# A change to a kernel

A Trainium2 kernel in Tile. Each change is traced through the code before it is run; then its result is given, and at the end why.

## The kernel

This version passes the check below. Parts that the changes do not touch are left out, as marked.

~~~python
from contextlib import ExitStack
from itertools import chain
import concourse.bass as bass
import concourse.tile as tile
from concourse import mybir
from concourse.masks import make_identity
from concourse._compat import with_exitstack
F32 = mybir.dt.float32
HALF = mybir.dt.float32r
I32 = mybir.dt.int32
AF = mybir.ActivationFunctionType
ALU = mybir.AluOpType
AX = mybir.AxisListType
PSUM = bass.MemoryType.PSUM
DRAM = bass.MemoryType.DRAM
P = 128
EPS = 1e-5
ROUND = 12582912.0
LOG2E = 1.4426950408889634
LN2_HI = 0.693359375
LN2_LO = -2.12194440e-4
TWO_OVER_PI = 0.6366197723675814
# ... lines 23 to 25 left out
N_MOD = 10
SHIFT_A, SCALE_A, GATE_A, SHIFT_F, SCALE_F, GATE_F, SCALE_C, SHIFT_C, GAMMA, BETA = range(N_MOD)
V_D, V_B1, V_B2, V_LNG, V_LNB, V_BQ, V_BK, V_BV, V_BP = 40, 44, 60, 64, 68, 72, 76, 80, 84
V_LRE, V_LIM, V_STEP = 88, 89, 90
N_VECS = 91
# ... lines 31 to 52 left out
):
    nc = tc.nc
    NB, L, D = x.shape
    KC = D // P
    CH = 512
    TT = CH // P
    NCH = L // CH
    FC = w1.shape[1] // P
    NH, HD = 16, 32
    NG = D // P
    NKT = L // P
    NQ = L // CH
    const = ctx.enter_context(tc.tile_pool(name="const", bufs=1))
    small = ctx.enter_context(tc.tile_pool(name="small", bufs=2))
    dpool = ctx.enter_context(tc.tile_pool(name="dpool", bufs=1, space=DRAM))
    vec = const.tile([P, N_VECS], F32, name="vec")
    nc.sync.dma_start(vec, vecs)
    cond = const.tile([P, KC, NB], F32, name="cond")
    nc.sync.dma_start(cond, condT.rearrange("(k p) b -> p k b", p=P))
    ident = const.tile([P, P], F32, name="ident")
    make_identity(nc, ident)
    mod = const.tile([P, N_MOD, KC, NB], F32, name="mod")
    u_scale = const.tile([P, KC, NB], F32, name="u_scale")
    z_scale = const.tile([P, KC, NB], F32, name="z_scale")
    z_shift = const.tile([P, KC, NB], F32, name="z_shift")
    gate_b2 = const.tile([P, KC, NB], F32, name="gate_b2")
    s_scale = const.tile([P, KC, NB], F32, name="s_scale")
    s_shift = const.tile([P, KC, NB], F32, name="s_shift")
    x2 = [dpool.tile([L, D], F32, name=f"x2_{b}") for b in range(NB)]
    kd = [dpool.tile([2, D, L], F32, name=f"kd_{b}") for b in range(NB)]
    qd = [dpool.tile([2, D, L], F32, name=f"qd_{b}") for b in range(NB)]
    vd = [dpool.tile([L, D], F32, name=f"vd_{b}") for b in range(NB)]
    od = [dpool.tile([D, L], F32, name=f"od_{b}") for b in range(NB)]
    sd = [dpool.tile([NH, L], F32, name=f"sd_{b}") for b in range(NB)]
    invd = [dpool.tile([NH, L], F32, name=f"invd_{b}") for b in range(NB)]
    def per_feature(at):
        return vec[:, at : at + KC].unsqueeze(2).to_broadcast([P, KC, NB])
    def rsqrt(v, y, n):
        nc.vector.tensor_scalar(
            y.bitcast(I32), v.bitcast(I32), -0.5, float(0x5F3759DF), ALU.mult, ALU.add
        )
        for _ in range(3):
            a = small.tile([P, n], F32, name="rs_a", tag=f"rs_a{n}")
            nc.vector.tensor_mul(a, y, y)
            b = small.tile([P, n], F32, name="rs_b", tag=f"rs_b{n}")
            nc.vector.tensor_mul(b, a, v)
            c = small.tile([P, n], F32, name="rs_c", tag=f"rs_c{n}")
            nc.vector.tensor_scalar(c, b, -0.5, 1.5, ALU.mult, ALU.add)
            nc.vector.tensor_mul(y, y, c)
    def ln_stats(src, n, mean, rstd):
        mv = small.tile([P, n, 2], F32, name="ln_mv", tag=f"ln_mv{n}")
        for t in range(n):
            st = small.tile([P, 6], F32, name="ln_st", tag="ln_st", bufs=4)
            nc.vector.bn_stats(st, src[:, t, :])
            nc.vector.bn_aggr(mv[:, t, :], st)
        v = small.tile([P, n], F32, name="ln_v", tag=f"ln_v{n}")
        nc.vector.tensor_scalar(v, mv[:, :, 1], EPS, None, ALU.add)
        nc.vector.tensor_copy(mean, mv[:, :, 0])
        rsqrt(v, rstd, n)
    def normalise(dst, src, mean, rstd, t):
        nc.vector.tensor_scalar(
            dst, src, mean[:, t : t + 1], rstd[:, t : t + 1], ALU.subtract, ALU.mult
        )
    def to_features(dst, xn, scale, shift, b, psum, tag):
        for k in range(KC):
            pt = psum.tile([P, CH], F32, name="pt_tf", tag=tag)
            for t in range(TT):
                nc.tensor.transpose(pt[:, t * P : (t + 1) * P], xn[:, t, k * P : (k + 1) * P], ident)
            nc.scalar.activation(
                dst[:, k, :], pt, AF.Identity,
                bias=shift[:, k, b : b + 1], scale=scale[:, k, b : b + 1],
            )
    def halves(hi, lo, psum, bias):
        nc.scalar.activation(hi, psum, AF.Identity, bias=bias, scale=1.0)
        nc.vector.scalar_tensor_tensor(lo, psum, bias, hi.bitcast(F32), ALU.add, ALU.subtract)
    def along_rows(dst, cols, psum, tag):
        pt = psum.tile([P, CH], F32, name="pt_ar", tag=tag)
        for k in range(KC):
            nc.tensor.matmul(
                pt[:, k * P : (k + 1) * P], cols[k].to_broadcast([P, P]), ident,
                start=True, stop=True,
            )
        nc.scalar.copy(dst, pt)
    with ExitStack() as one:
        xpool = one.enter_context(tc.tile_pool(name="xpool", bufs=3))
        xnp = one.enter_context(tc.tile_pool(name="xnp", bufs=1))
        wts = one.enter_context(tc.tile_pool(name="wts", bufs=1))
        s5c = one.enter_context(tc.tile_pool(name="s5c", bufs=1))
        gates = one.enter_context(tc.tile_pool(name="gates", bufs=1))
        feat = one.enter_context(tc.tile_pool(name="feat", bufs=1))
        s5w = one.enter_context(tc.tile_pool(name="s5w", bufs=1))
        work = one.enter_context(tc.tile_pool(name="work", bufs=2))
        ps = one.enter_context(tc.tile_pool(name="ps", bufs=2, space=PSUM))
        def load_x(b, c):
            xt = xpool.tile([P, TT, D], F32, name=f"x_{b}_{c}", tag="x")
            nc.sync.dma_start(xt, x[b, c * CH : (c + 1) * CH, :].rearrange("(t p) d -> p t d", p=P))
            return xt
# ... lines 150 to 152 left out
        for m, (src, at) in enumerate(sources):
            wm = feat.tile([P, KC, D], F32, name="wm", tag=("zT", "hT", "uT")[m % 3])
            nc.sync.dma_start(wm, src[:, at : at + D].rearrange("(k p) f -> p k f", p=P))
            pm = ps.tile([P, CH], F32, name="pm", tag="ps")
            for k in range(KC):
                nc.tensor.matmul(pm[:NB, :], cond[:, k, :], wm[:, k, :], start=k == 0, stop=k == KC - 1)
            row = s5w.tile([NB, D], F32, name="row", tag=f"m{m % 2}")
            nc.scalar.copy(row, pm[:NB, :])
            pr = ps.tile([P, CH], F32, name="pr", tag="ps")
# ... lines 162 to 169 left out
        tmp = small.tile([P, KC, NB], F32, name="zs")
# ... lines 171 to 178 left out
        def col(name):
            return s5c.tile([P, 1], F32, name=name)
        def ts(dst, a, s1, s2, op0, op1=None):
            if op1 is None:
                nc.vector.tensor_scalar(dst, a, s1, None, op0)
            else:
                nc.vector.tensor_scalar(dst, a, s1, s2, op0, op1)
        def stt(dst, a, s, b, op0, op1):
            nc.vector.scalar_tensor_tensor(dst, a, s, b, op0, op1)
        def poly(dst, r, cs):
            ts(dst, r, cs[-1], None, ALU.mult)
            for c in reversed(cs[1:-1]):
                stt(dst, dst, c, r, ALU.add, ALU.mult)
            ts(dst, dst, cs[0], None, ALU.add)
        def exp_full(dst, a, n):
            q, k, r = col(f"{n}q"), col(f"{n}k"), col(f"{n}r")
            ts(q, a, 88.0, -87.0, ALU.min, ALU.max)
            ts(k, q, LOG2E, ROUND, ALU.mult, ALU.add)
            ts(k, k, ROUND, None, ALU.subtract)
            stt(r, k, -LN2_HI, q, ALU.mult, ALU.add)
            stt(r, k, -LN2_LO, r, ALU.mult, ALU.add)
            poly(dst, r, [1.0, 1.0, 1 / 2, 1 / 6, 1 / 24, 1 / 120, 1 / 720, 1 / 5040])
            e = s5c.tile([P, 1], I32, name=f"{n}e")
            ts(e, k, 127.0, 8388608.0, ALU.add, ALU.mult)
            nc.vector.tensor_mul(dst, dst, e.bitcast(F32))
# ... lines 204 to 229 left out
        t_re = s5c.tile([P, CH], F32, name="t_re")
        t_im = s5c.tile([P, CH], F32, name="t_im")
# ... lines 232 to 241 left out
        while n < CH:
            ta = s5c.tile([P, CH // 2], F32, name="ta")
            tb = s5c.tile([P, CH // 2], F32, name="tb")
# ... lines 245 to 267 left out
        bT_re = s5c.tile([P, KC, P], F32, name="bT_re")
        bT_im = s5c.tile([P, KC, P], F32, name="bT_im")
        c2_re = s5c.tile([P, D], F32, name="c2_re")
        c2_im = s5c.tile([P, D], F32, name="c2_im")
        diag_d = s5c.tile([P, KC, P], F32, name="diag_d")
        br = s5w.tile([P, D], F32, name="br", tag="m2")
        bi = s5w.tile([P, D], F32, name="bi", tag="m3")
# ... lines 275 to 278 left out
        bb_re = s5w.tile([P, D], F32, name="bb_re", tag="m4")
        bb_im = s5w.tile([P, D], F32, name="bb_im", tag="m5")
# ... lines 281 to 284 left out
        for dst, src in ((bT_re, bb_re), (bT_im, bb_im)):
            pb = ps.tile([P, CH], F32, name="pb", tag="ps")
# ... lines 287 to 293 left out
        w1_sb = wts.tile([P, KC, FC * P], F32, name="w1_sb")
        w2_sb = wts.tile([P, FC, D], F32, name="w2_sb")
# ... lines 296 to 304 left out
        for name, src in (("wk", w_kT), ("wq", w_qT), ("wv", w_vT)):
            w = wts.tile([P, KC, D], F32, name=name)
# ... lines 307 to 309 left out
        bv_row = wts.tile([P, D], F32, name="bv_row")
        along_rows(bv_row, [vec[:, V_BV + k : V_BV + k + 1] for k in range(KC)], ps, "ps")
        bp_row = wts.tile([P, D], F32, name="bp_row")
        along_rows(bp_row, [vec[:, V_BP + k : V_BP + k + 1] for k in range(KC)], ps, "ps")
        gate = {}
        last = {}
        def batch_gates(b):
            made = []
            for name, cols in (("gate_a", mod[:, GATE_A]), ("gate_f", mod[:, GATE_F]), ("gb2", gate_b2)):
                g = gates.tile([P, D], F32, name=f"{name}_{b}", tag=name)
                along_rows(g, [cols[:, k, b : b + 1] for k in range(KC)], ps, "ps")
                made.append(g)
            gate[b] = made
        def state_space(b, c):
            xc = xt[b, c]
            mean = small.tile([P, TT], F32, name="mean")
            rstd = small.tile([P, TT], F32, name="rstd")
            ln_stats(xc, TT, mean, rstd)
            xn = xnp.tile([P, TT, D], F32, name="xn")
# ... lines 329 to 331 left out
            uT = feat.tile([P, KC, CH], F32, name="uT")
# ... lines 333 to 335 left out
            for w in (bT_re, bT_im):
                pu = ps.tile([P, CH], F32, name="pu", tag="ps")
# ... lines 338 to 340 left out
            m = [s5w.tile([P, CH], F32, name=f"m{i}") for i in range(6)]
# ... lines 342 to 352 left out
            h_re = s5w.tile([P, CH], F32, name="h_re")
            h_im = s5w.tile([P, CH], F32, name="h_im")
# ... lines 355 to 360 left out
            for i, h in enumerate((h_re, h_im)):
                keep = small.tile([P, 1], F32, name=f"last{i}")
                nc.vector.tensor_copy(keep, h[:, CH - 1 : CH])
                last[b, i] = keep
            yield
            for t in range(TT):
                cols = slice(t * P, (t + 1) * P)
                pa = ps.tile([P, CH], F32, name="pa", tag="ps")
                nc.tensor.matmul(pa, h_re[:, cols], c2_re, start=True, stop=False)
                nc.tensor.matmul(pa, h_im[:, cols], c2_im, start=False, stop=False)
                for k in range(KC):
                    nc.tensor.matmul(
                        pa[:, k * P : (k + 1) * P], uT[:, k, cols], diag_d[:, k, :],
                        start=False, stop=k == KC - 1,
                    )
                g = work.tile([P, D], F32, name="gated")
                nc.vector.tensor_mul(g, pa, gate[b][0])
                nc.gpsimd.tensor_tensor(xc[:, t, :], xc[:, t, :], g, ALU.add)
                if t % 2:
                    yield
        def feed_forward(b, c, beside):
            xc = xt[b, c]
            mean = small.tile([P, TT], F32, name="mean")
            rstd = small.tile([P, TT], F32, name="rstd")
            ln_stats(xc, TT, mean, rstd)
            xn = xnp.tile([P, TT, D], F32, name="xn")
            for t in range(TT):
                normalise(xn[:, t, :], xc[:, t, :], mean, rstd, t)
                nc.gpsimd.tensor_tensor(xc[:, t, :], xc[:, t, :], gate[b][2], ALU.add)
            zT = feat.tile([P, KC, CH], F32, name="zT")
            to_features(zT, xn, z_scale, z_shift, b, ps, "ps")
            po = ps.tile([P, TT, D], F32, name="po", bufs=1)
            def second(f, hid):
                for t in range(TT):
                    nc.tensor.matmul(
                        po[:, t, :], hid[:, t * P : (t + 1) * P], w2_sb[:, f, :],
                        start=f == 0, stop=f == FC - 1,
                    )
            before = None
            for f in range(FC):
                ph = ps.tile([P, CH], F32, name="ph")
                for k in range(KC):
                    nc.tensor.matmul(
                        ph, w1_sb[:, k, f * P : (f + 1) * P], zT[:, k, :], start=k == 0, stop=k == KC - 1
                    )
                hid = work.tile([P, CH], F32, name="hid", bufs=3)
                nc.scalar.activation(
                    hid, ph, AF.Gelu_apprx_tanh, bias=vec[:, V_B1 + f : V_B1 + f + 1], scale=1.0
                )
                if before is not None:
                    second(*before)
                before = (f, hid)
                next(beside, None)
            second(*before)
            for t in range(TT):
                g = work.tile([P, D], F32, name="gated")
                nc.vector.tensor_mul(g, po[:, t, :], gate[b][1])
                nc.gpsimd.tensor_tensor(xc[:, t, :], xc[:, t, :], g, ALU.add)
            for _ in beside:
                pass
        def attention_inputs(b, c):
            xc = xt.pop((b, c))
            at = slice(c * CH, (c + 1) * CH)
            mean = small.tile([P, TT], F32, name="mean")
            rstd = small.tile([P, TT], F32, name="rstd")
            ln_stats(xc, TT, mean, rstd)
            xn = xnp.tile([P, TT, D], F32, name="xn")
            for t in range(TT):
                normalise(xn[:, t, :], xc[:, t, :], mean, rstd, t)
                nc.gpsimd.tensor_tensor(xc[:, t, :], xc[:, t, :], bp_row, ALU.add)
            nc.sync.dma_start(x2[b][at, :].rearrange("(t p) d -> p t d", p=P), xc)
            yield
            hT = feat.tile([P, KC, CH], F32, name="hT")
            to_features(hT, xn, s_scale, s_shift, b, ps, "ps")
            yield
            for w, bias, dst in ((wk, V_BK, kd[b]), (wq, V_BQ, qd[b])):
                for g in range(KC):
                    pk = ps.tile([P, CH], F32, name="pk", tag="ps")
                    for k in range(KC):
                        nc.tensor.matmul(
                            pk, w[:, k, g * P : (g + 1) * P], hT[:, k, :], start=k == 0, stop=k == KC - 1
                        )
                    hi = work.tile([P, CH], HALF, name="hi")
                    lo = work.tile([P, CH], HALF, name="lo", bufs=1)
                    halves(hi, lo, pk, vec[:, bias + g : bias + g + 1])
                    nc.sync.dma_start(dst[0, g * P : (g + 1) * P, at], hi.bitcast(F32))
                    nc.sync.dma_start(dst[1, g * P : (g + 1) * P, at], lo.bitcast(F32))
                    yield
            for t in range(TT):
                pv = ps.tile([P, CH], F32, name="pv", tag="ps")
                for k in range(KC):
                    nc.tensor.matmul(
                        pv, hT[:, k, t * P : (t + 1) * P], wv[:, k, :], start=k == 0, stop=k == KC - 1
                    )
                vt = work.tile([P, D], F32, name="vt", tag="gated")
                nc.vector.tensor_add(vt, pv, bv_row)
                nc.sync.dma_start(vd[b][c * CH + t * P : c * CH + (t + 1) * P, :], vt)
                yield
        batch_gates(order[0][0])
        for _ in state_space(*order[0]):
            pass
        behind = iter(())
        for i, (b, c) in enumerate(order):
            ahead = iter(())
            if i + 1 < len(order):
                after = order[i + 1]
                xt[after] = load_x(*after)
                if after[0] not in gate:
                    batch_gates(after[0])
                ahead = state_space(*after)
            feed_forward(b, c, chain(behind, ahead))
            behind = attention_inputs(b, c)
        for _ in behind:
            pass
    NX = 10
    NY = NKT - NX
    YW = NY * P // 2
    with ExitStack() as two:
        fixed = two.enter_context(tc.tile_pool(name="fixed", bufs=1))
        kpool = two.enter_context(tc.tile_pool(name="kpool", bufs=4))
        qpool = two.enter_context(tc.tile_pool(name="qpool", bufs=4))
        ring = two.enter_context(tc.tile_pool(name="ring", bufs=21))
        ppool = two.enter_context(tc.tile_pool(name="ppool", bufs=3))
        rows = two.enter_context(tc.tile_pool(name="rows", bufs=2))
        work = two.enter_context(tc.tile_pool(name="work2", bufs=2))
        ps = two.enter_context(tc.tile_pool(name="ps2", bufs=1, space=PSUM))
        dsum = two.enter_context(tc.tile_pool(name="dsum", bufs=3, space=DRAM))
        ISQ = 1.0 / float(D) ** 0.5
        NPAIR = NH // 2
        blocks = [(b, p, c) for b in range(NB) for p in range(NPAIR) for c in range(NQ)]
        kst, qst, shifts, runs, tops = {}, {}, {}, {}, {}
        kept, probs, outs = {}, {}, {}
        wp = fixed.tile([P, KC, D], F32, name="wp")
        nc.sync.dma_start(wp, w_pT.rearrange("(k p) f -> p k f", p=P))
        nc.gpsimd.tensor_scalar(wp, wp, ISQ, None, ALU.mult)
        vst = [fixed.tile([P, NKT, 3, HD], F32, name=f"v{i}") for i in range(2)]
        for v in vst:
            nc.gpsimd.memset(v[:, :, 1, :], 1.0)
        def load_k(i):
            b, p, _ = blocks[NQ * i]
            for e in range(2):
                f = slice(HD * (2 * p + e), HD * (2 * p + e + 1))
                ks = kpool.tile([P, L], HALF, name="ks")
                for r in range(4):
                    nc.sync.dma_start(ks[32 * r : 32 * r + 32, :].bitcast(F32), kd[b][r % 2, f, :])
                kst[i, e] = ks
        def load_q(n):
            b, p, c = blocks[n]
            qs = qpool.tile([P, 2, CH], HALF, name="qs")
            for e in range(2):
                f = slice(HD * (2 * p + e), HD * (2 * p + e + 1))
                for i in range(4):
                    at = slice(32 * i, 32 * i + 32)
                    nc.sync.dma_start(qs[at, e, :].bitcast(F32), qd[b][i // 2, f, c * CH : (c + 1) * CH])
            qst[n] = qs
        def load_v(i):
            b, p, _ = blocks[NQ * i]
            for e in range(2):
                f = slice(HD * (2 * p + e), HD * (2 * p + e + 1))
                nc.sync.dma_start(vst[i % 2][:, :, 2 * e, :], vd[b][:, f].rearrange("(t p) d -> p t d", p=P))
        def raw_scores(n, kt):
            s = ps.tile([P, 2, CH], F32, name="s", bufs=2)
            for e in range(2):
                nc.tensor.matmul(
                    s[:, e, :], kst[n // NQ, e][:, kt * P : (kt + 1) * P], qst[n][:, e, :],
                    start=True, stop=True,
                )
            return s
        def keep(n, kt):
            s = raw_scores(n, kt)
            x = ring.tile([P, 2, CH], F32, name="x")
            nc.scalar.copy(x, s)
            kept[n, kt] = x
            if kt == 1:
                runs[n] = rows.tile([P, 2, CH], F32, name="run")
            if kt > 0:
                nc.vector.tensor_tensor(runs[n], s, kept[n, 0] if kt == 1 else runs[n], ALU.max)
        def across(n, e, t):
            if (e, t) == (0, 0):
                tops[n] = small.tile([P, 2 * TT, 2], F32, name="top", bufs=3)
            m = ps.tile([P, 2, CH], F32, name="m")
            for i in range(2):
                k = NX * P + i * YW
                nc.tensor.matmul(
                    m[:, i, :YW], qst[n][:, e, t * P : (t + 1) * P], kst[n // NQ, e][:, k : k + YW],
                    start=True, stop=True,
                )
            j = e * TT + t
            nc.vector.tensor_reduce(tops[n][:, j, 0:1], m[:, :, :YW], AX.XY, ALU.max, negate=True)
        def turn_run(n, e):
            pt = ps.tile([P, TT, P], F32, name="pt_run", tag="pt")
            for t in range(TT):
                nc.tensor.transpose(pt[:, t, :], runs[n][:, e, t * P : (t + 1) * P], ident)
            nc.vector.tensor_reduce(tops[n][:, e * TT : (e + 1) * TT, 1], pt, AX.X, ALU.max, negate=True)
            if e == 1:
                neg = small.tile([P, 2 * TT], F32, name="neg", bufs=3)
                nc.vector.tensor_reduce(neg, tops[n], AX.X, ALU.min)
                tops[n] = neg
                runs.pop(n)
        def spread(n):
            pt = ps.tile([P, CH], F32, name="pt_neg", tag="pt")
            nc.tensor.transpose(pt[: 2 * TT, :P], tops.pop(n), ident)
            row = small.tile([2 * TT, P], F32, name="neg_row")
            nc.scalar.copy(row, pt[: 2 * TT, :P])
            flat = dsum.tile([1, 2 * CH], F32, name="flat")
            nc.sync.dma_start(flat.rearrange("o (t p) -> (o t) p", p=P), row)
            shift = rows.tile([P, 2, CH], F32, name="shift")
            nc.sync.dma_start(shift.rearrange("p e q -> p (e q)"), flat.to_broadcast([P, 2 * CH]))
            shifts[n] = shift
        def take_off(n, kt):
            x = kept[n, kt]
            nc.gpsimd.tensor_tensor(x, x, shifts[n], ALU.add)
        def make(n, kt):
            s = raw_scores(n, kt)
            x = ppool.tile([P, 2, CH], F32, name="pT")
            nc.vector.tensor_tensor(x, s, shifts[n], ALU.add)
            kept[n, kt] = x
        def exponentials(n, kt):
            x = kept.pop((n, kt))
            nc.scalar.activation(x, x, AF.Exp)
            probs[n, kt] = x
        def weighted(n, kt, first, final):
            if first:
                outs[n] = ps.tile([P, CH], F32, name="o")
            x = probs.pop((n, kt))
            v = vst[(n // NQ) % 2]
            for e in range(2):
                nc.tensor.matmul(
                    outs[n][64 * e : 64 * e + 64, :], v[:, kt, e : e + 2, :], x[:, e, :],
                    start=first, stop=final,
                )
            if final:
                b, p, c = blocks[n]
                raw = work.tile([P, CH], F32, name="raw")
                nc.scalar.copy(raw, outs.pop(n))
                cols = slice(c * CH, (c + 1) * CH)
                for e in range(2):
                    j = 2 * p + e
                    nc.sync.dma_start(od[b][HD * j : HD * j + HD, cols], raw[96 * e : 96 * e + 32, :])
                    nc.sync.dma_start(sd[b][j : j + 1, cols], raw[32 + 32 * e : 33 + 32 * e, :])
        held, ending = {}, {}
        def last_rows(b):
            g_row = rows.tile([P, D], F32, name="g_row", bufs=1)
            along_rows(g_row, [s_scale[:, k, b : b + 1] for k in range(KC)], ps, "pt")
            t_row = rows.tile([P, D], F32, name="t_row", bufs=1)
            along_rows(t_row, [s_shift[:, k, b : b + 1] for k in range(KC)], ps, "pt")
            ending[b] = g_row, t_row
        def fetch_sums(b, c):
            sm = small.tile([P, 64], F32, name="sm")
            nc.sync.dma_start(sm, sd[b][:, c * CH : (c + 1) * CH].rearrange("h (s i) -> h s i", i=64))
            held[b, c, "sm"] = sm
        def invert(b, c):
            sm = held.pop((b, c, "sm"))
            nc.vector.reciprocal(sm, sm)
            nc.sync.dma_start(invd[b][:, c * CH : (c + 1) * CH].rearrange("h (s i) -> h s i", i=64), sm)
        def fetch(b, qt):
            at = slice(qt * P, (qt + 1) * P)
            o4 = work.tile([P, NG, P], F32, name="o4")
            nc.sync.dma_start(o4, od[b][:, at].rearrange("(g r) q -> r g q", r=P))
            by = work.tile([P, NG, P], F32, name="by")
            heads = invd[b][:, at].rearrange("(g j) q -> j g q", j=4)
            for j in range(4):
                nc.sync.dma_start(
                    by[32 * j : 32 * j + 32, :, :], heads[j : j + 1, :, :].to_broadcast([32, NG, P])
                )
            xr = work.tile([P, D], F32, name="xr")
            nc.sync.dma_start(xr, x2[b][at, :])
            nc.gpsimd.tensor_tensor(o4, o4, by, ALU.mult)
            held[b, qt] = o4, xr
        def project(b, qt):
            o4, h = held[b, qt]
            if b == NB - 1:
                py = ps.tile([P, 2, CH], F32, name="py2", tag="m")[:, 0, :]
            else:
                py = ps.tile([P, CH], F32, name="py", tag="pt")
            for g in range(NG):
                nc.tensor.matmul(py, o4[:, g, :], wp[:, g, :], start=g == 0, stop=g == NG - 1)
            nc.vector.tensor_add(h, py, h)
            st = small.tile([P, 6], F32, name="st3")
            nc.vector.bn_stats(st, h)
            mv = small.tile([P, 2], F32, name="mv3", bufs=3)
            nc.vector.bn_aggr(mv, st)
            held[b, qt] = h, mv
        def deviation(b, qt):
            h, mv = held[b, qt]
            w = ps.tile([P, 3], F32, name="dev", tag="pt")
            v, c = w[:, 0:1], w[:, 1:2]
            half = small.tile([P, 1], F32, name="half3")
            y = small.tile([P, 1], F32, name="scale3", bufs=3)
            nc.vector.tensor_scalar(v, mv[:, 1:2], EPS, None, ALU.add)
            nc.vector.tensor_scalar(half, v, -0.5, None, ALU.mult)
            nc.vector.tensor_scalar(
                y.bitcast(I32), v.bitcast(I32), -0.5, float(0x5F3759DF), ALU.mult, ALU.add
            )
            for _ in range(3):
                nc.vector.tensor_scalar(c, y, y, half, ALU.mult, ALU.mult)
                nc.vector.scalar_tensor_tensor(y, c, 1.5, y, ALU.add, ALU.mult)
            shift = small.tile([P, 1], F32, name="shift3", bufs=3)
            nc.vector.tensor_scalar(c, mv[:, 0:1], y, None, ALU.mult)
            nc.vector.tensor_scalar(shift, c, -1.0, None, ALU.mult)
            held[b, qt] = h, y, shift
        def last_norm(b, qt):
            h, scale, shift = held.pop((b, qt))
            g_row, t_row = ending[b]
            z = ps.tile([P, CH], F32, name="z", tag="pt")
            nc.scalar.activation(z, h, AF.Identity, bias=shift, scale=scale)
            y = work.tile([P, D], F32, name="y", tag="by")
            nc.vector.tensor_tensor(y, z, g_row, ALU.mult)
            nc.gpsimd.tensor_tensor(h, h, t_row, ALU.add)
            nc.gpsimd.tensor_tensor(y, y, h, ALU.add)
            nc.sync.dma_start(out[b, qt * P : (qt + 1) * P, :], y)
        AHEAD = 15
        NP = 8
        twice = (3, 7)
        keeps, m = [], 0
        for i in range(NP):
            w = 2 if i in twice else 1
            keeps.append(list(range(m, m + w)))
            m += w
        uses, kx, ky = [], 0, NX
        for i in range(NP):
            if (i + AHEAD) % NP in twice:
                uses.append([kx, kx + 1])
                kx += 2
            else:
                uses.append([kx, ky])
                kx += 1
                ky += 1
        assert m == NX and kx == NX and ky == NKT
        due = {}
        def after(j, what, *args):
            due.setdefault(j, []).append((what, args))
        N = len(blocks)
        FIRST = -AHEAD - 8
        for i in range(N // NQ):
            after(max(FIRST, NP * NQ * i - AHEAD - 12), load_k, i)
            after(max(FIRST + 3, NP * NQ * i - 9), load_v, i)
        for n in range(N):
            after(max(FIRST + 1 + n, NP * n - AHEAD - 6), load_q, n)
            after(NP * n - AHEAD + NP + 1, turn_run, n, 0)
            after(NP * n - AHEAD + NP + 3, turn_run, n, 1)
            after(NP * n - AHEAD + NP + 4, spread, n)
        for b in range(NB):
            for c in range(NQ):
                n = (b * NPAIR + NPAIR - 1) * NQ + c
                j = NP * (n + 1) + 3
                after(j, fetch_sums, b, c)
                after(j + 2, invert, b, c)
                if b == NB - 1:
                    j, gap = j + 4, 2
                else:
                    j, gap = NP * (NPAIR * NQ * (b + 1) + 2 + 4 * c), 7
                if c == 0:
                    after(j, last_rows, b)
                for t in range(TT):
                    qt = c * TT + t
                    after(j + gap * t, fetch, b, qt)
                    after(j + gap * t + 3, project, b, qt)
                    after(j + gap * t + 4, deviation, b, qt)
                    after(j + gap * t + 5, last_norm, b, qt)
        with tc.manual_schedule():
            def run_due(j):
                for what, args in due.pop(j, ()):
                    what(*args)
            def block_at(j):
                n, i = divmod(j, NP)
                return (n, i) if 0 <= n < N else (None, i)
            for j in range(FIRST, NP * N + 2):
                run_due(j)
                n, i = block_at(j + AHEAD)
                todo = list(keeps[i]) if n is not None else []
                now, k = block_at(j)
                if now is not None and uses[k][1] >= NX:
                    make(now, uses[k][1])
                if n is not None:
                    across(n, i // TT, i % TT)
                if now is not None:
                    exponentials(now, uses[k][0])
                for kt in todo:
                    keep(n, kt)
                if now is not None:
                    exponentials(now, uses[k][1])
                n, i = block_at(j + 1)
                if n is not None:
                    for kt in uses[i]:
                        if kt < NX:
                            take_off(n, kt)
                n, i = block_at(j - 1)
                if n is not None:
                    for h, kt in enumerate(uses[i]):
                        weighted(n, kt, i == 0 and h == 0, i == NP - 1 and h == 1)
            for j in sorted(due):
                run_due(j)
def kernel(**inputs):
# ... lines 755 to 758 left out
    z, o = "L0_cond_", "L1_cond_"
    def cols(v):
        return v.reshape(-1, P).T
    wqkv = a[o + "Wqkv"].reshape(16, 32, 3, 512)
    bqkv = a[o + "bqkv"].reshape(16, 32, 3)
    vecs = np.concatenate(
        [cols(a[z + "bm"]), cols(a[z + "bc"]), cols(a[o + "bg"]), cols(a[o + "bb"]),
         cols(a[z + "D_diag"]), cols(a[z + "b1"]), cols(a[z + "b2"]),
         cols(a[o + "ln_g"]), cols(a[o + "ln_b"])]
        + [cols(bqkv[:, :, i].reshape(512)) for i in range(3)]
        + [cols(a[o + "bp"]), cols(a[z + "Lam_re"]), cols(a[z + "Lam_im"]), cols(a[z + "log_step"])],
        axis=1,
    )
# ... lines 772 to 792 left out
    args = [
        nc.dram_tensor(k, v.shape, mybir.dt.from_np(v.dtype), kind="ExternalInput").ap()
        for k, v in feeds.items()
    ]
    args.append(nc.dram_tensor("out_0", a["x"].shape, F32, kind="ExternalOutput").ap())
    with tile.TileContext(nc) as tc:
        tile_s5_block_then_sln_attention(tc, *args)
    return run_bass_kernel_spmd(nc, [feeds], core_ids=[0]).results[0]["out_0"]
~~~

## The check

Each version is built for the chip and then run in the instruction-level simulator with its race detector on. The run must end, and the outputs must be finite and agree with the reference within bounds. A version can fail by a data race, a semaphore race, a deadlock, NaN or inf, wrong values, a read of memory that it has not written, or a refusal by the build. The simulator fills memory that was never written with NaN and refuses most reads of bytes that still belong to an earlier tile. Tile gives a tile its slot at its first write; tiles of one tag take their slots in the order in which the code first writes them, while other ready work may be reordered; a deadlock over slots is found when the kernel is built.

## Change 1, to the kernel above

~~~diff
--- before.py
+++ after.py
@@ -480,7 +480,7 @@
         kpool = two.enter_context(tc.tile_pool(name="kpool", bufs=4))
         qpool = two.enter_context(tc.tile_pool(name="qpool", bufs=4))
         ring = two.enter_context(tc.tile_pool(name="ring", bufs=21))
-        ppool = two.enter_context(tc.tile_pool(name="ppool", bufs=3))
+        ppool = two.enter_context(tc.tile_pool(name="ppool", bufs=2))
         rows = two.enter_context(tc.tile_pool(name="rows", bufs=2))
         work = two.enter_context(tc.tile_pool(name="work2", bufs=2))
         ps = two.enter_context(tc.tile_pool(name="ps2", bufs=1, space=PSUM))
@@ -488,8 +488,17 @@
         ISQ = 1.0 / float(D) ** 0.5
         NPAIR = NH // 2
         blocks = [(b, p, c) for b in range(NB) for p in range(NPAIR) for c in range(NQ)]
+        u, v = NPAIR - 2, NPAIR - 1
+        blocks[-2 * NQ :] = [(NB - 1, p, c) for p, c in (
+            (u, 0), (u, 1), (u, 2), (v, 0), (v, 1), (v, 2), (u, 3), (v, 3))]
+        pairs, opens = [], []
+        for n, (b, p, _) in enumerate(blocks):
+            if (b, p) not in pairs:
+                pairs.append((b, p))
+                opens.append(n)
+        pair_of = [pairs.index((b, p)) for b, p, _ in blocks]
         kst, qst, shifts, runs, tops = {}, {}, {}, {}, {}
-        kept, probs, outs = {}, {}, {}
+        kept, probs, outs, ends = {}, {}, {}, {}
         wp = fixed.tile([P, KC, D], F32, name="wp")
         nc.sync.dma_start(wp, w_pT.rearrange("(k p) f -> p k f", p=P))
         nc.gpsimd.tensor_scalar(wp, wp, ISQ, None, ALU.mult)
@@ -497,7 +506,7 @@
         for v in vst:
             nc.gpsimd.memset(v[:, :, 1, :], 1.0)
         def load_k(i):
-            b, p, _ = blocks[NQ * i]
+            b, p = pairs[i]
             for e in range(2):
                 f = slice(HD * (2 * p + e), HD * (2 * p + e + 1))
                 ks = kpool.tile([P, L], HALF, name="ks")
@@ -514,7 +523,7 @@
                     nc.sync.dma_start(qs[at, e, :].bitcast(F32), qd[b][i // 2, f, c * CH : (c + 1) * CH])
             qst[n] = qs
         def load_v(i):
-            b, p, _ = blocks[NQ * i]
+            b, p = pairs[i]
             for e in range(2):
                 f = slice(HD * (2 * p + e), HD * (2 * p + e + 1))
                 nc.sync.dma_start(vst[i % 2][:, :, 2 * e, :], vd[b][:, f].rearrange("(t p) d -> p t d", p=P))
@@ -522,7 +531,7 @@
             s = ps.tile([P, 2, CH], F32, name="s", bufs=2)
             for e in range(2):
                 nc.tensor.matmul(
-                    s[:, e, :], kst[n // NQ, e][:, kt * P : (kt + 1) * P], qst[n][:, e, :],
+                    s[:, e, :], kst[pair_of[n], e][:, kt * P : (kt + 1) * P], qst[n][:, e, :],
                     start=True, stop=True,
                 )
             return s
@@ -542,7 +551,7 @@
             for i in range(2):
                 k = NX * P + i * YW
                 nc.tensor.matmul(
-                    m[:, i, :YW], qst[n][:, e, t * P : (t + 1) * P], kst[n // NQ, e][:, k : k + YW],
+                    m[:, i, :YW], qst[n][:, e, t * P : (t + 1) * P], kst[pair_of[n], e][:, k : k + YW],
                     start=True, stop=True,
                 )
             j = e * TT + t
@@ -583,7 +592,7 @@
             if first:
                 outs[n] = ps.tile([P, CH], F32, name="o")
             x = probs.pop((n, kt))
-            v = vst[(n // NQ) % 2]
+            v = vst[pair_of[n] % 2]
             for e in range(2):
                 nc.tensor.matmul(
                     outs[n][64 * e : 64 * e + 64, :], v[:, kt, e : e + 2, :], x[:, e, :],
@@ -596,8 +605,14 @@
                 cols = slice(c * CH, (c + 1) * CH)
                 for e in range(2):
                     j = 2 * p + e
-                    nc.sync.dma_start(od[b][HD * j : HD * j + HD, cols], raw[96 * e : 96 * e + 32, :])
                     nc.sync.dma_start(sd[b][j : j + 1, cols], raw[32 + 32 * e : 33 + 32 * e, :])
+                for e in range(2):
+                    j = 2 * p + e
+                    if n == len(blocks) - 1:
+                        dst = ends["o"][1][64 + HD * e : 64 + HD * e + HD, 1, :]
+                    else:
+                        dst = od[b][HD * j : HD * j + HD, cols]
+                    nc.sync.dma_start(dst, raw[96 * e : 96 * e + 32, :])
         held, ending = {}, {}
         def last_rows(b):
             g_row = rows.tile([P, D], F32, name="g_row", bufs=1)
@@ -605,14 +620,16 @@
             t_row = rows.tile([P, D], F32, name="t_row", bufs=1)
             along_rows(t_row, [s_shift[:, k, b : b + 1] for k in range(KC)], ps, "pt")
             ending[b] = g_row, t_row
-        def fetch_sums(b, c):
+        def fetch_sums(b, c, heads=slice(0, NH), width=64):
+            src = sd[b][heads, c * CH : (c + 1) * CH].rearrange("h (s i) -> h s i", i=width)
             sm = small.tile([P, 64], F32, name="sm")
-            nc.sync.dma_start(sm, sd[b][:, c * CH : (c + 1) * CH].rearrange("h (s i) -> h s i", i=64))
-            held[b, c, "sm"] = sm
-        def invert(b, c):
+            rows_used = src.shape[0] * src.shape[1]
+            nc.sync.dma_start(sm[:rows_used, :width], src)
+            held[b, c, "sm"] = sm[:rows_used, :width]
+        def invert(b, c, heads=slice(0, NH), width=64):
             sm = held.pop((b, c, "sm"))
             nc.vector.reciprocal(sm, sm)
-            nc.sync.dma_start(invd[b][:, c * CH : (c + 1) * CH].rearrange("h (s i) -> h s i", i=64), sm)
+            nc.sync.dma_start(invd[b][heads, c * CH : (c + 1) * CH].rearrange("h (s i) -> h s i", i=width), sm)
         def fetch(b, qt):
             at = slice(qt * P, (qt + 1) * P)
             o4 = work.tile([P, NG, P], F32, name="o4")
@@ -623,24 +640,33 @@
                 nc.sync.dma_start(
                     by[32 * j : 32 * j + 32, :, :], heads[j : j + 1, :, :].to_broadcast([32, NG, P])
                 )
-            xr = work.tile([P, D], F32, name="xr")
+            xr = work.tile([P, D], F32, name="xr", bufs=3)
             nc.sync.dma_start(xr, x2[b][at, :])
+            held[b, qt] = o4, by, xr
+        def divide(b, qt):
+            o4, by, xr = held[b, qt]
             nc.gpsimd.tensor_tensor(o4, o4, by, ALU.mult)
             held[b, qt] = o4, xr
-        def project(b, qt):
-            o4, h = held[b, qt]
-            if b == NB - 1:
+        def project(b, qt, groups=tuple(range(NG))):
+            o4, h, *py = held[b, qt]
+            if py:
+                py = py[0]
+            elif len(groups) == NG:
                 py = ps.tile([P, 2, CH], F32, name="py2", tag="m")[:, 0, :]
             else:
                 py = ps.tile([P, CH], F32, name="py", tag="pt")
-            for g in range(NG):
+            for g in groups:
                 nc.tensor.matmul(py, o4[:, g, :], wp[:, g, :], start=g == 0, stop=g == NG - 1)
+            held[b, qt] = o4, h, py
+            if groups[-1] == NG - 1:
+                held[b, qt] = h, moments(h, py)
+        def moments(h, py):
             nc.vector.tensor_add(h, py, h)
             st = small.tile([P, 6], F32, name="st3")
             nc.vector.bn_stats(st, h)
-            mv = small.tile([P, 2], F32, name="mv3", bufs=3)
+            mv = small.tile([P, 2], F32, name="mv3", bufs=4)
             nc.vector.bn_aggr(mv, st)
-            held[b, qt] = h, mv
+            return mv
         def deviation(b, qt):
             h, mv = held[b, qt]
             w = ps.tile([P, 3], F32, name="dev", tag="pt")
@@ -660,15 +686,84 @@
             nc.vector.tensor_scalar(shift, c, -1.0, None, ALU.mult)
             held[b, qt] = h, y, shift
         def last_norm(b, qt):
-            h, scale, shift = held.pop((b, qt))
-            g_row, t_row = ending[b]
+            h, scale, shift = held[b, qt]
             z = ps.tile([P, CH], F32, name="z", tag="pt")
             nc.scalar.activation(z, h, AF.Identity, bias=shift, scale=scale)
-            y = work.tile([P, D], F32, name="y", tag="by")
-            nc.vector.tensor_tensor(y, z, g_row, ALU.mult)
-            nc.gpsimd.tensor_tensor(h, h, t_row, ALU.add)
+            y = work.tile([P, D], F32, name="y")
+            nc.vector.tensor_tensor(y, z, ending[b][0], ALU.mult)
+            held[b, qt] = h, y
+        def close(b, qt):
+            h, y = held.pop((b, qt))
+            nc.gpsimd.tensor_tensor(h, h, ending[b][1], ALU.add)
             nc.gpsimd.tensor_tensor(y, y, h, ALU.add)
             nc.sync.dma_start(out[b, qt * P : (qt + 1) * P, :], y)
+        LB, LC = NB - 1, NQ - 1
+        def spare(name):
+            return ring.tile([P, 2, CH], F32, name=name, tag="x")
+        def end_fetch():
+            cols = slice(LC * CH, (LC + 1) * CH)
+            ends["o"] = [spare("o01"), spare("o23")]
+            ends["by"] = [spare("by01"), spare("by23")]
+            ends["h"] = [spare("h01"), spare("h23")]
+            for g in range(NG - 1):
+                nc.sync.dma_start(ends["o"][g // 2][:, g % 2, :], od[LB][g * P : g * P + P, cols])
+                end_divisors(range(4 * g, 4 * g + 4))
+            for t in range(TT):
+                at = slice((LC * TT + t) * P, (LC * TT + t + 1) * P)
+                nc.sync.dma_start(ends["h"][t // 2][:, t % 2, :], x2[LB][at, :])
+        def end_fetch_more():
+            cols = slice(LC * CH, (LC + 1) * CH)
+            nc.sync.dma_start(ends["o"][1][: P // 2, 1, :], od[LB][D - P : D - P // 2, cols])
+        def end_divisors(heads):
+            cols = slice(LC * CH, (LC + 1) * CH)
+            for j in heads:
+                at = slice(HD * (j % 4), HD * (j % 4) + HD)
+                nc.sync.dma_start(
+                    ends["by"][j // 8][at, j // 4 % 2, :], invd[LB][j : j + 1, cols].to_broadcast([HD, CH])
+                )
+        def end_divide(g):
+            o, by = ends["o"][g // 2][:, g % 2, :], ends["by"][g // 2][:, g % 2, :]
+            nc.gpsimd.tensor_tensor(o, o, by, ALU.mult)
+        def end_project(groups):
+            if "py" not in ends:
+                ends["py"] = [ps.tile([P, 2, CH], F32, name="py4", tag="s", bufs=2) for _ in range(2)]
+            for t in range(TT):
+                for g in groups:
+                    nc.tensor.matmul(
+                        ends["py"][t // 2][:, t % 2, :], ends["o"][g // 2][:, g % 2, t * P : (t + 1) * P],
+                        wp[:, g, :], start=g == 0, stop=g == NG - 1,
+                    )
+        def end_last():
+            late = slice(NH - 4, NH)
+            fetch_sums(LB, LC, late, 32)
+            invert(LB, LC, late, 32)
+            end_divisors(range(NH - 4, NH))
+            o, by = ends["o"][1][:, 1, :], ends["by"][1][:, 1, :]
+            nc.vector.tensor_tensor(o, o, by, ALU.mult)
+            end_project([NG - 1])
+            g_row, t_row = ending[LB]
+            mv = small.tile([P, TT, 2], F32, name="mv4")
+            for t in range(TT):
+                h, py = ends["h"][t // 2][:, t % 2, :], ends["py"][t // 2][:, t % 2, :]
+                nc.vector.tensor_add(h, py, h)
+                st = small.tile([P, 6], F32, name="st3")
+                nc.vector.bn_stats(st, h)
+                nc.vector.bn_aggr(mv[:, t, :], st)
+            v = small.tile([P, TT], F32, name="v4")
+            scale = small.tile([P, TT], F32, name="scale4")
+            shift = small.tile([P, TT], F32, name="shift4")
+            nc.vector.tensor_scalar(v, mv[:, :, 1], EPS, None, ALU.add)
+            rsqrt(v, scale, TT)
+            nc.vector.scalar_tensor_tensor(shift, mv[:, :, 0], -1.0, scale, ALU.mult, ALU.mult)
+            for t in range(TT):
+                qt = LC * TT + t
+                h = ends["h"][t // 2][:, t % 2, :]
+                y = ends["o"][t // 2][:, t % 2, :]
+                nc.scalar.activation(y, h, AF.Identity, bias=shift[:, t : t + 1], scale=scale[:, t : t + 1])
+                nc.gpsimd.tensor_tensor(h, h, t_row, ALU.add)
+                nc.vector.tensor_tensor(y, y, g_row, ALU.mult)
+                nc.vector.tensor_tensor(y, y, h, ALU.add)
+                nc.sync.dma_start(out[LB, qt * P : (qt + 1) * P, :], y)
         AHEAD = 15
         NP = 8
         twice = (3, 7)
@@ -692,9 +787,10 @@
             due.setdefault(j, []).append((what, args))
         N = len(blocks)
         FIRST = -AHEAD - 8
-        for i in range(N // NQ):
-            after(max(FIRST, NP * NQ * i - AHEAD - 12), load_k, i)
-            after(max(FIRST + 3, NP * NQ * i - 9), load_v, i)
+        for i, n in enumerate(opens):
+            free = NP * (max(m for m in range(N) if pair_of[m] == i - 2) + 1) if i > 1 else FIRST
+            after(max(free, NP * n - AHEAD - 12), load_k, i)
+            after(max(FIRST + 3, NP * n - 9), load_v, i)
         for n in range(N):
             after(max(FIRST + 1 + n, NP * n - AHEAD - 6), load_q, n)
             after(NP * n - AHEAD + NP + 1, turn_run, n, 0)
@@ -702,22 +798,38 @@
             after(NP * n - AHEAD + NP + 4, spread, n)
         for b in range(NB):
             for c in range(NQ):
-                n = (b * NPAIR + NPAIR - 1) * NQ + c
-                j = NP * (n + 1) + 3
+                j = NP * (blocks.index((b, NPAIR - 1, c)) + 1) + 1
+                if (b, c) == (LB, LC):
+                    most = slice(0, NH - 4)
+                    j = NP * (N - 1) - 2
+                    after(j - 3, fetch_sums, b, c, most)
+                    after(j - 1, invert, b, c, most)
+                    after(j + 1, end_fetch)
+                    after(NP * (N - 1) + 3, end_fetch_more)
+                    for g in range(NG - 1):
+                        after(j + 5 + g, end_divide, g)
+                    after(NP * N + 2, end_project, list(range(NG - 1)))
+                    after(NP * N + 20, end_last)
+                    continue
                 after(j, fetch_sums, b, c)
                 after(j + 2, invert, b, c)
-                if b == NB - 1:
-                    j, gap = j + 4, 2
-                else:
-                    j, gap = NP * (NPAIR * NQ * (b + 1) + 2 + 4 * c), 7
                 if c == 0:
-                    after(j, last_rows, b)
+                    after(j + 2, last_rows, b) if b == LB else after(NP * (NPAIR * NQ * (b + 1) + 2), last_rows, b)
                 for t in range(TT):
                     qt = c * TT + t
-                    after(j + gap * t, fetch, b, qt)
-                    after(j + gap * t + 3, project, b, qt)
-                    after(j + gap * t + 4, deviation, b, qt)
-                    after(j + gap * t + 5, last_norm, b, qt)
+                    if b == LB:
+                        k = j + 3 + 2 * t
+                        after(k + 3, project, b, qt)
+                    else:
+                        k = NP * (NPAIR * NQ * (b + 1) + 2 + 3 * qt // 2) + 3
+                        for g in range(NG):
+                            after(k + 3 + g, project, b, qt, (g,))
+                    last = k + 3 if b == LB else k + 6
+                    after(k, fetch, b, qt)
+                    after(k + 2, divide, b, qt)
+                    after(last + 1, deviation, b, qt)
+                    after(last + 2, last_norm, b, qt)
+                    after(last + 3, close, b, qt)
         with tc.manual_schedule():
             def run_due(j):
                 for what, args in due.pop(j, ()):
~~~

### Trace

1. Hunks in order.
- ppool `bufs` 3 to 2.
- Last eight `blocks` reordered; new `pairs`, `opens`, `pair_of`, `ends`.
- `load_k`, `load_v`, `raw_scores`, `across`, `weighted` index by pair instead of `n // NQ`.
- `weighted` stores sums first; block N-1 sends its outputs to `ends["o"][1]`.
- `fetch_sums`/`invert` take heads and width.
- `fetch` split by `divide`, xr three bufs; `project` by groups, `pt` or `m` tag; `moments`, mv3 four bufs.
- `last_norm` gives y its own tag; `close` is new.
- `end_*`: six spare tiles on ring tag "x", `py4` on PSUM tag "s", new small tiles.
- Schedule times rewritten.

2. Constants. The assert `ky == NKT` gives NKT = 16, so L = 2048, NQ = 4, TT = 4, NPAIR = 8. NB is not printed; NB = 2 is taken, so N = 64, LB = 1, LC = 3. `uses` by hand: [0,1],[2,10],[3,11],[4,12],[5,6],[7,13],[8,14],[9,15].

3. ppool with two slots. `make` at j writes a pT; `weighted` for it is issued at the end of j+1. `make` at j+1 is the second live tile. `make` at j+2 comes after that `weighted` in program order, and its own score matmul stands behind it on PE. Two slots suffice, with no cycle.

4. Block order. Blocks 56 to 63 are (6,0),(6,1),(6,2),(7,0),(7,1),(7,2),(6,3),(7,3). Pair 14 opens at 56, pair 15 at 59. Does K of pair 15 overwrite live K? `load_k(15)` runs at max(8*56, 472-27) = 448; pair 13's last `make` is block 55, j = 447. The first use for block 59 is `across` at j = 457. Pairs 14 and 15 fill the four slots to the end. For a middle pair i, free is 32i-32 and the load is at 32i-27, the same as before.

5. V. `load_v(15)` is at 463 into `vst[1]`; pair 13's last `weighted` is at 448 and block 59's first at 473. `load_v(14)` is at 439 into `vst[0]`; pair 12 ended at 416. Interleaving 14 and 15 uses both tiles without reload. The ones in column 1 remain.

6. Could the split `project` deadlock on the single `pt` slot? For b = 0, k = 8*(34 + 3*qt//2) + 3, so k mod 8 = 3; the groups run at k+3..k+6, residues 6, 7, 0, 1, and `py` stays open over them. Other `pt` users: `turn_run` at 8n-6 and 8n-4 (residues 2, 4), `spread` at 8n-3 (5), `deviation` at k+7 (2), `last_norm` at k+8 (3), `last_rows(0)` at 272, before the first k = 275. None falls between residue 6 and 1. The last qt has k = 451 and closes at 460; `last_rows(1)` is at 483, so the `g_row` slot is also free. The bank holds one accumulation group with `start=g == 0` once.

7. Work tiles. For LB, k steps by 2: o4 lives k..k+3, and the third fetch at k+4 finds it done. by ends at k+2. xr lives to `close` at k+6, and the fourth fetch is also at k+6; `close` of the earlier t was put into `due` first, so it comes first. y lives k+5 to k+6. mv, scale3 and shift3 end within one or two trips. For b = 0, xr lives nine trips with fetches at least eight apart, so two are live.

8. Data readiness for c = 0..2 of LB: blocks 59, 60, 61 finish at 480, 488, 496; sums are fetched at 481, 489, 497, inverted two later, fetches start at 484, 492, 500. Pair 6 for those chunks finished sooner. For b = 0, c = 3 sums are at 257, invert at 259, first fetch 275.

9. Spares on the ring. `end_fetch` is at 503. The last `keep` was at 496. Live then: block 63's ten tiles and block 62's kt 8 and 9, twelve in all; plus six is 18 of 21. Every other tile has had its `weighted`.

10. Who writes the `ends` bytes? At 499/501 the sums of heads 0..11 are inverted; their chunk-3 blocks ended long before. Rows used: 12*8 = 96, `sm[:96, :64]`. At 503, groups 0..2 of o, their divisors, and all four h slices arrive. `end_fetch_more` at 507 reads od rows 384..447, heads 12 and 13, which block 62 stored at 504. Block 63, final at 512, writes partitions 64..127 of `ends["o"][1][:, 1, :]`: `64 + HD * e` gives 64 and 96, heads 14 and 15, from raw 0 and 96. So group 3 is complete before `end_last` at 532. Divisors for heads 12..15 land in `ends["by"][1][at, 1, :]` at 0, 32, 64, 96.

11. `end_last` sums: 4 heads, width 32, 4*16 = 64 rows, `sm[:64, :32]`. Element count 2048 on both sides, and dim 0 splits 4 by 16, the same sort of split as 16 by 8 before. `reciprocal` touches only written bytes. sd chunk 3 for heads 12..15 was stored at 504 and 512.

12. PSUM at the end. `py4` takes both "s" slots at 514; the last scores were made at 511. Each t owns one 512-column bank, opened at g = 0, closed at g = 3, with no other matmul there between, as the Trainium skill on PSUM asks (one opening matmul per group in a bank, then accumulate). `end_divide` at 507..509 precedes 514.

13. Final norm. `tensor_add(h, py, h)` has one PSUM input. shift = -mean*scale; y = h*scale + shift, times g_row, plus h + t_row: the former formula. y overwrites `ends["o"]` after all sixteen matmuls of `end_project` in program order, so a tracked dependency orders it. GpSimd ops touch SBUF only. `rsqrt` on [P, 4] uses existing tag rs_a4.

14. SBUF space in the second part, bytes per partition.
- fixed 8192+12288 = 20480; kpool 32768; qpool 16384; ring 86016; ppool 8192.
- rows 2*4096*2 + 2*2048 = 20480; work2 (raw 2, o4 2, by 2, xr 3, y 2)*2048 = 22528.
- These give 206848.
- const about 1440; small about 3300 with the new tiles.
- Total near 211590 against 208 KiB = 212992, which the Trainium skill on SBUF gives only as approximate.

It fits by about 1.4 KiB. Left-out lines could hold further small tiles; those are not guessed at.

15. Names: `v` from `u, v` is used before `for v in vst` rebinds it; `sm` keys (b, c, "sm") do not collide, since `invert` of c = 2 and `fetch_sums` of c = 3 meet at 499 with different keys and two slots.

16. Weighing. No ordering, slot or value fault follows from the printed lines. The riskiest new access is the direct write of block 63 into half of `ends["o"][1]`, closed by `end_fetch` at 503 preceding 512 and `end_last` at 532 following it. The remaining doubt is the narrow space margin. The forecast is that the version passes.

Verdict before the run: it passes the check (chance of passing: 77 in 100).

### Result

The version passed the check. It also gave the right result on a Trainium2 chip.

## Why change 1 passed

A near version produced NaN or inf:

~~~text
NonfiniteError: sd_1_90 has 1024 nan elements, 14.285714285714285%
~~~

From that version to this one:

~~~diff
--- before.py
+++ after.py
@@ -706,11 +706,13 @@
             ends["by"] = [spare("by01"), spare("by23")]
             ends["h"] = [spare("h01"), spare("h23")]
-            for g in range(NG):
-                r = P if g < NG - 1 else P // 2
-                nc.sync.dma_start(ends["o"][g // 2][:r, g % 2, :], od[LB][g * P : g * P + r, cols])
-                end_divisors(range(4 * g, 4 * g + r // HD))
+            for g in range(NG - 1):
+                nc.sync.dma_start(ends["o"][g // 2][:, g % 2, :], od[LB][g * P : g * P + P, cols])
+                end_divisors(range(4 * g, 4 * g + 4))
             for t in range(TT):
                 at = slice((LC * TT + t) * P, (LC * TT + t + 1) * P)
                 nc.sync.dma_start(ends["h"][t // 2][:, t % 2, :], x2[LB][at, :])
+        def end_fetch_more():
+            cols = slice(LC * CH, (LC + 1) * CH)
+            nc.sync.dma_start(ends["o"][1][: P // 2, 1, :], od[LB][D - P : D - P // 2, cols])
         def end_divisors(heads):
             cols = slice(LC * CH, (LC + 1) * CH)
@@ -721,6 +723,5 @@
                 )
         def end_divide(g):
-            at = slice(0, P) if g < NG - 1 else slice(0, P // 2)
-            o, by = ends["o"][g // 2][at, g % 2, :], ends["by"][g // 2][at, g % 2, :]
+            o, by = ends["o"][g // 2][:, g % 2, :], ends["by"][g // 2][:, g % 2, :]
             nc.gpsimd.tensor_tensor(o, o, by, ALU.mult)
         def end_project(groups):
@@ -734,10 +735,9 @@
                     )
         def end_last():
-            late = slice(NH - 2, NH)
-            fetch_sums(LB, LC, late, 16)
-            invert(LB, LC, late, 16)
-            end_divisors(range(NH - 2, NH))
-            at = slice(P // 2, P)
-            o, by = ends["o"][1][at, 1, :], ends["by"][1][at, 1, :]
+            late = slice(NH - 4, NH)
+            fetch_sums(LB, LC, late, 32)
+            invert(LB, LC, late, 32)
+            end_divisors(range(NH - 4, NH))
+            o, by = ends["o"][1][:, 1, :], ends["by"][1][:, 1, :]
             nc.vector.tensor_tensor(o, o, by, ALU.mult)
             end_project([NG - 1])
@@ -801,10 +801,11 @@
                 j = NP * (blocks.index((b, NPAIR - 1, c)) + 1) + 1
                 if (b, c) == (LB, LC):
-                    most = slice(0, NH - 2)
+                    most = slice(0, NH - 4)
                     j = NP * (N - 1) - 2
                     after(j - 3, fetch_sums, b, c, most)
                     after(j - 1, invert, b, c, most)
                     after(j + 1, end_fetch)
-                    for g in range(NG):
+                    after(NP * (N - 1) + 3, end_fetch_more)
+                    for g in range(NG - 1):
                         after(j + 5 + g, end_divide, g)
                     after(NP * N + 2, end_project, list(range(NG - 1)))
~~~

The easiest place to break is the last chunk of batch 1, whose sums and outputs are read before the reordered blocks finish. Heads 12 and 13 belong to block 62, heads 14 and 15 to block 63. Their final `weighted` calls are at trips 504 and 512, while the early `fetch_sums` runs at 502 - 3 = 499.

`most = slice(0, NH - 4)` limits that read to heads 0 to 11, whose chunk-3 blocks ended by trip 448. `late = slice(NH - 4, NH)` reads the other four at 532. `end_fetch_more`, at 507, reads the od rows of heads 12 and 13 after 504.

The near version had `most = slice(0, NH - 2)`. At 499 it read 14 heads × 512 = 7168 elements of `sd`, and heads 12 and 13 were unwritten: 1024 elements, 14.2857%, exactly the message's count, in `sd_1_90`, batch 1.

Its `end_fetch`, at 503, also took od rows 384 to 447 one trip before block 62 stored them. That is likely a second fault, hidden by the first (not run alone).

The deciding rule comes from the code and the stated check: a read traced before its write is not ordered behind it, and unwritten memory holds NaN. The near version on a chip: not run.

The trace in hindsight. The forecast was right. Step 10 decided it, with step 11. It places the sums of heads 0..11 at 499/501 after blocks that "ended long before", the od rows of block 62 at 507 after 504, and step 11 the sums of heads 12..15 after 504 and 512. The near run failed at exactly that early sum read.



Step 16 ranks the direct write of block 63 as riskiest, but the near run shows the sums were the place that broke. Steps 2 and 14 rested on guesses: NB = 2, and "about 3300" bytes for small beside left-out lines. The pass settles the space doubt of about 1.4 KiB; the message's `sd_1` agrees with LB = 1.

To carry over. When the block order changes and a tail reads DRAM results early, compute for each head the trip of its last store and check that every early read, sums as well as outputs, comes in a later trip.
